# Initialising the value buffers of both layers before their per-chunk fill and their store to DRAM

A Trainium2 kernel in raw Bass, reviewed for correctness before it was run.

## The reference

~~~python
import numpy as np
import jax
import jax.numpy as jnp
def _softmax(x, axis=-1):
    return jax.nn.softmax(x, axis=axis)
def _gelu(x):
    return jax.nn.gelu(x, approximate=True)
def _silu(x):
    return jax.nn.silu(x)
def _sigmoid(x):
    return jax.nn.sigmoid(x)
def _layernorm(x, axis=-1, eps=1e-05):
    m = jnp.mean(x, axis=axis, keepdims=True)
    v = jnp.var(x, axis=axis, keepdims=True)
    return (x - m) / jnp.sqrt(v + eps)
def _scatter_add(tgt, idx, src, axis=0):
    return tgt.at[idx].add(src)
def _segment_sum(src, seg, n):
    return jax.ops.segment_sum(src, seg, n)
kernel_name = 'mk_xattn_ffn_d2_seqx_r8_af0eaa'
def setup_inputs(seed: int=0):
    np.random.seed(seed)
    _w = jnp.asarray
    def _rec_inputs():
        import jax
        import jax.numpy as jnp
        _rk = jax.random.key(seed)
        x = -0.0002928 + 1 * jax.random.normal(jax.random.fold_in(_rk, 1), (4, 256, 128), jnp.float32)
        _lenS = 256 - jax.random.randint(jax.random.fold_in(_rk, 7), (4,), 0, max(1, 256 // 4) + 1, jnp.int32)
        _lenS2 = 1601 - jax.random.randint(jax.random.fold_in(_rk, 8), (4,), 0, max(1, 1601 // 4) + 1, jnp.int32)
        _ctx_1024P = jax.random.normal(jax.random.fold_in(_rk, 11), (4, 16, 128), jnp.float32)
        _ctx_1024c = jax.random.dirichlet(jax.random.fold_in(_rk, 511), 0.3 * jnp.ones((16,), jnp.float32), (4, 1601))
        _ctx_1024t = jnp.einsum('bsk,bkd->bsd', _ctx_1024c, _ctx_1024P)
        _ctx_1024t = _ctx_1024t * jax.lax.rsqrt(jnp.mean(jnp.square(_ctx_1024t)) + 1e-12) * 0.953939
        ctx_1024 = -1.39393e-06 + 0.999914 * (_ctx_1024t + 0.3 * jax.random.normal(jax.random.fold_in(_rk, 611), (4, 1601, 128), jnp.float32))
        _validS = jnp.arange(256)[None, :] < _lenS[:, None]
        _validS2 = jnp.arange(1601)[None, :] < _lenS2[:, None]
        _causal = jnp.tril(jnp.ones((256, 256), dtype=bool))
        mask_Bx1xSxS2_if1 = jnp.where(jnp.ones((4, 1, 256, 1601), dtype=bool), 1, 0).astype(jnp.int32)
        return (x, ctx_1024, mask_Bx1xSxS2_if1)
    x, ctx_1024, mask_Bx1xSxS2_if1 = _rec_inputs()
    def _L0_xattn_setup():
        import jax, jax.numpy as jnp
        import numpy as np
        D_MODEL = 128
        NUM_HEADS = 16
        HEAD_DIM = D_MODEL // NUM_HEADS
        SCALE = HEAD_DIM ** (-0.5)
        BIAS_LEN = 128
        ROPE_BASE = 10000.0
        LN_EPS = 1e-05
        def _layernorm(x, gamma, beta):
            mu = jnp.mean(x, axis=-1, keepdims=True)
            var = jnp.mean(jnp.square(x - mu), axis=-1, keepdims=True)
            return (x - mu) * jax.lax.rsqrt(var + LN_EPS) * gamma + beta
        def _rope(x, cos, sin):
            half = HEAD_DIM // 2
            c = cos[None, None, :, :]
            s = sin[None, None, :, :]
            x_even, x_odd = (x[..., :half], x[..., half:])
            return jnp.concatenate([x_even * c - x_odd * s, x_even * s + x_odd * c], axis=-1)
        def _temporal_bias(L_q, L_kv):
            pos = jnp.arange(BIAS_LEN, dtype=jnp.float32)
            dist = jnp.abs(pos[None, :] - pos[:, None])
            bias = jnp.exp(-dist * 0.1) - dist * 0.05
            if L_q <= BIAS_LEN and L_kv <= BIAS_LEN:
                return bias[:L_q, :L_kv]
            return jax.image.resize(bias, (L_q, L_kv), method='bilinear')
        key = jax.random.key(seed)
        ks = jax.random.split(key, 8)
        B, Lq, Lkv = (8, 64, 64)
        return {'decoder_hidden': jax.random.normal(ks[0], (B, Lq, D_MODEL), jnp.float32), 'encoder_output': jax.random.normal(ks[1], (B, Lkv, D_MODEL), jnp.float32), 'Wqkv': jax.random.normal(ks[2], (3 * D_MODEL, D_MODEL), jnp.float32) * 0.02, 'Wout': jax.random.normal(ks[3], (D_MODEL, D_MODEL), jnp.float32) * 0.02, 'b_out': jnp.zeros((D_MODEL,), jnp.float32), 'Wgate': jax.random.normal(ks[4], (D_MODEL, D_MODEL), jnp.float32) * 0.02, 'b_gate': jnp.zeros((D_MODEL,), jnp.float32), 'gamma': jnp.ones((D_MODEL,), jnp.float32), 'beta': jnp.zeros((D_MODEL,), jnp.float32)}
    _L0_xattn_all = _L0_xattn_setup()
    _L0_xattn_in = {k: v for k, v in _L0_xattn_all.items() if k in ('Wqkv', 'Wout', 'b_out', 'Wgate', 'b_gate', 'gamma', 'beta')}
    del _L0_xattn_all
    def _L0_ffn_setup():
        import jax, jax.numpy as jnp
        import numpy as np
        D_MODEL = 128
        key = jax.random.key(seed)
        k_x, k_w, k_a1, k_a2 = jax.random.split(key, 4)
        x = jax.random.normal(k_x, (4, 256, D_MODEL), dtype=jnp.float32)
        weight = jax.random.normal(k_w, (D_MODEL, D_MODEL), dtype=jnp.float32) * 0.02
        aux_weight1 = jax.random.normal(k_a1, (D_MODEL, D_MODEL), dtype=jnp.float32) * 0.02
        aux_weight2 = jax.random.normal(k_a2, (D_MODEL, D_MODEL), dtype=jnp.float32) * 0.02
        bias = jnp.zeros((D_MODEL,), dtype=jnp.float32)
        return {'x': x, 'weight': weight, 'aux_weight1': aux_weight1, 'aux_weight2': aux_weight2, 'bias': bias}
    _L0_ffn_all = _L0_ffn_setup()
    _L0_ffn_in = {k: v for k, v in _L0_ffn_all.items() if k in ('weight', 'aux_weight1', 'aux_weight2', 'bias')}
    del _L0_ffn_all
    def _L1_xattn_setup():
        import jax, jax.numpy as jnp
        import numpy as np
        H = 16
        key = jax.random.key(seed)
        ks = jax.random.split(key, 11)
        B, S, D = (2, 256, 128)
        scale = 0.02
        return {'query': jax.random.normal(ks[0], (B, S, D), jnp.float32), 'key': jax.random.normal(ks[1], (B, S, D), jnp.float32), 'value': jax.random.normal(ks[2], (B, S, D), jnp.float32), 'mask': jnp.ones((B, 1, S, S), jnp.int32), 'wq': jax.random.normal(ks[3], (D, D), jnp.float32) * scale, 'bq': jax.random.normal(ks[4], (D,), jnp.float32) * scale, 'wk': jax.random.normal(ks[5], (D, D), jnp.float32) * scale, 'bk': jax.random.normal(ks[6], (D,), jnp.float32) * scale, 'wv': jax.random.normal(ks[7], (D, D), jnp.float32) * scale, 'bv': jax.random.normal(ks[8], (D,), jnp.float32) * scale, 'wo': jax.random.normal(ks[9], (D, D), jnp.float32) * scale, 'bo': jax.random.normal(ks[10], (D,), jnp.float32) * scale}
    _L1_xattn_all = _L1_xattn_setup()
    _L1_xattn_in = {k: v for k, v in _L1_xattn_all.items() if k in ('wq', 'bq', 'wk', 'bk', 'wv', 'bv', 'wo', 'bo')}
    del _L1_xattn_all
    def _L1_ffn_setup():
        import jax, jax.numpy as jnp
        import numpy as np
        B, S, D, E, K = (4, 256, 128, 8, 2)
        EPS, W_THRES, TEMP = (0.0001, 0.1, 1.0)
        key = jax.random.key(seed)
        k1, k2, k3, k4, k5 = jax.random.split(key, 5)
        x = jax.random.normal(k1, (B, S, D), dtype=jnp.float32)
        gate_W = jax.random.normal(k2, (D, E), dtype=jnp.float32) * 0.02
        gate_b = jnp.zeros((E,), dtype=jnp.float32)
        expert_W = jax.random.normal(k3, (E, D, D), dtype=jnp.float32) * 0.02
        expert_b = jnp.zeros((E, D), dtype=jnp.float32)
        return {'x': x, 'gate_W': gate_W, 'gate_b': gate_b, 'expert_W': expert_W, 'expert_b': expert_b}
    _L1_ffn_all = _L1_ffn_setup()
    _L1_ffn_in = {k: v for k, v in _L1_ffn_all.items() if k in ('gate_W', 'gate_b', 'expert_W', 'expert_b')}
    del _L1_ffn_all
    return {'x': x, 'ctx_1024': ctx_1024, 'mask_Bx1xSxS2_if1': mask_Bx1xSxS2_if1, 'L0_xattn_Wqkv': _L0_xattn_in['Wqkv'], 'L0_xattn_Wout': _L0_xattn_in['Wout'], 'L0_xattn_b_out': _L0_xattn_in['b_out'], 'L0_xattn_Wgate': _L0_xattn_in['Wgate'], 'L0_xattn_b_gate': _L0_xattn_in['b_gate'], 'L0_xattn_gamma': _L0_xattn_in['gamma'], 'L0_xattn_beta': _L0_xattn_in['beta'], 'L0_ffn_weight': _L0_ffn_in['weight'], 'L0_ffn_aux_weight1': _L0_ffn_in['aux_weight1'], 'L0_ffn_aux_weight2': _L0_ffn_in['aux_weight2'], 'L0_ffn_bias': _L0_ffn_in['bias'], 'L1_xattn_wq': _L1_xattn_in['wq'], 'L1_xattn_bq': _L1_xattn_in['bq'], 'L1_xattn_wk': _L1_xattn_in['wk'], 'L1_xattn_bk': _L1_xattn_in['bk'], 'L1_xattn_wv': _L1_xattn_in['wv'], 'L1_xattn_bv': _L1_xattn_in['bv'], 'L1_xattn_wo': _L1_xattn_in['wo'], 'L1_xattn_bo': _L1_xattn_in['bo'], 'L1_ffn_gate_W': _L1_ffn_in['gate_W'], 'L1_ffn_gate_b': _L1_ffn_in['gate_b'], 'L1_ffn_expert_W': _L1_ffn_in['expert_W'], 'L1_ffn_expert_b': _L1_ffn_in['expert_b']}
def reference(x, ctx_1024, mask_Bx1xSxS2_if1, L0_xattn_Wqkv, L0_xattn_Wout, L0_xattn_b_out, L0_xattn_Wgate, L0_xattn_b_gate, L0_xattn_gamma, L0_xattn_beta, L0_ffn_weight, L0_ffn_aux_weight1, L0_ffn_aux_weight2, L0_ffn_bias, L1_xattn_wq, L1_xattn_bq, L1_xattn_wk, L1_xattn_bk, L1_xattn_wv, L1_xattn_bv, L1_xattn_wo, L1_xattn_bo, L1_ffn_gate_W, L1_ffn_gate_b, L1_ffn_expert_W, L1_ffn_expert_b):
    import jax
    import jax.numpy as jnp
    def _L0_xattn_ref(decoder_hidden, encoder_output, Wqkv, Wout, b_out, Wgate, b_gate, gamma, beta):
        import jax, jax.numpy as jnp
        import numpy as np
        D_MODEL = 128
        NUM_HEADS = 16
        HEAD_DIM = D_MODEL // NUM_HEADS
        SCALE = HEAD_DIM ** (-0.5)
        BIAS_LEN = 128
        ROPE_BASE = 10000.0
        LN_EPS = 1e-05
        def _layernorm(x, gamma, beta):
            mu = jnp.mean(x, axis=-1, keepdims=True)
            var = jnp.mean(jnp.square(x - mu), axis=-1, keepdims=True)
            return (x - mu) * jax.lax.rsqrt(var + LN_EPS) * gamma + beta
        def _rope(x, cos, sin):
            half = HEAD_DIM // 2
            c = cos[None, None, :, :]
            s = sin[None, None, :, :]
            x_even, x_odd = (x[..., :half], x[..., half:])
            return jnp.concatenate([x_even * c - x_odd * s, x_even * s + x_odd * c], axis=-1)
        def _temporal_bias(L_q, L_kv):
            pos = jnp.arange(BIAS_LEN, dtype=jnp.float32)
            dist = jnp.abs(pos[None, :] - pos[:, None])
            bias = jnp.exp(-dist * 0.1) - dist * 0.05
            if L_q <= BIAS_LEN and L_kv <= BIAS_LEN:
                return bias[:L_q, :L_kv]
            return jax.image.resize(bias, (L_q, L_kv), method='bilinear')
        B, L_q, _ = decoder_hidden.shape
        L_kv = encoder_output.shape[1]
        residual = decoder_hidden
        q_in = _layernorm(decoder_hidden, gamma, beta)
        kv_in = _layernorm(encoder_output, gamma, beta)
        q = q_in @ Wqkv[:D_MODEL].T
        k = kv_in @ Wqkv[D_MODEL:2 * D_MODEL].T
        v = kv_in @ Wqkv[2 * D_MODEL:].T
        q = q.reshape(B, L_q, NUM_HEADS, HEAD_DIM).transpose(0, 2, 1, 3)
        k = k.reshape(B, L_kv, NUM_HEADS, HEAD_DIM).transpose(0, 2, 1, 3)
        v = v.reshape(B, L_kv, NUM_HEADS, HEAD_DIM).transpose(0, 2, 1, 3)
        L = max(L_q, L_kv)
        inv_freq = 1.0 / ROPE_BASE ** (jnp.arange(0, HEAD_DIM, 2, dtype=jnp.float32) / HEAD_DIM)
        freqs = jnp.arange(L, dtype=jnp.float32)[:, None] * inv_freq[None, :]
        cos, sin = (jnp.cos(freqs), jnp.sin(freqs))
        q = _rope(q, cos[:L_q], sin[:L_q])
        k = _rope(k, cos[:L_kv], sin[:L_kv])
        scores = jnp.einsum('bhqd,bhkd->bhqk', q, k) * SCALE
        scores = scores + _temporal_bias(L_q, L_kv)[None, None, :, :]
        attn = jax.nn.softmax(scores, axis=-1)
        attended = jnp.einsum('bhqk,bhkd->bhqd', attn, v)
        attended = attended.transpose(0, 2, 1, 3).reshape(B, L_q, D_MODEL)
        attended = attended @ Wout.T + b_out
        gate = jax.nn.sigmoid(attended @ Wgate.T + b_gate)
        output = gate * attended + (1.0 - gate) * residual
        return output
    def _L0_ffn_ref(x, weight, aux_weight1, aux_weight2, bias):
        import jax, jax.numpy as jnp
        import numpy as np
        D_MODEL = 128
        h = jnp.einsum('btc,cd->btd', x, weight)
        h = jnp.einsum('btc,cd->btd', h, aux_weight1)
        h = jnp.einsum('btc,cd->btd', h, aux_weight2)
        return jnp.tanh(h + bias)
    def _L1_xattn_ref(query, key, value, mask, wq, bq, wk, bk, wv, bv, wo, bo):
        import jax, jax.numpy as jnp
        import numpy as np
        H = 16
        B, S, D = query.shape
        dk = D // H
        inv_sqrt_dk = np.float32(1.0 / np.sqrt(dk))
        def proj(x, w, b):
            y = x @ w.T + b
            return y.reshape(B, -1, H, dk).transpose(0, 2, 1, 3)
        q = proj(query, wq, bq)
        k = proj(key, wk, bk)
        v = proj(value, wv, bv)
        scores = jnp.einsum('bhqd,bhkd->bhqk', q, k) * inv_sqrt_dk
        scores = jnp.where(mask == 0, jnp.float32(-1000000000.0), scores)
        attn = jax.nn.softmax(scores, axis=-1)
        out = jnp.einsum('bhqk,bhkd->bhqd', attn, v)
        out = out.transpose(0, 2, 1, 3).reshape(B, S, D)
        return out @ wo.T + bo
    def _L1_ffn_ref(x, gate_W, gate_b, expert_W, expert_b):
        import jax, jax.numpy as jnp
        import numpy as np
        B, S, D, E, K = (4, 256, 128, 8, 2)
        EPS, W_THRES, TEMP = (0.0001, 0.1, 1.0)
        scores = jnp.maximum((x @ gate_W + gate_b) / TEMP, EPS)
        p = jax.nn.softmax(scores, axis=-1)
        _, topk_idx = jax.lax.top_k(p, K)
        topk_mask = jax.nn.one_hot(topk_idx, E, dtype=p.dtype).sum(-2) > 0
        w = jnp.maximum(p, W_THRES)
        w_gather = jnp.take_along_axis(w, topk_idx, axis=-1)
        total = jax.lax.stop_gradient(w_gather.sum(-1, keepdims=True))
        w = w / total
        comb = jnp.where(topk_mask, w, jnp.zeros_like(w))
        y = jnp.einsum('bsd,edf->bsef', x, expert_W) + expert_b
        out = jnp.einsum('bsef,bse->bsf', y, comb) / K
        return out
    x = x + _L0_xattn_ref(_layernorm(x, axis=-1), ctx_1024, L0_xattn_Wqkv, L0_xattn_Wout, L0_xattn_b_out, L0_xattn_Wgate, L0_xattn_b_gate, L0_xattn_gamma, L0_xattn_beta)
    x = x + _L0_ffn_ref(_layernorm(x, axis=-1), L0_ffn_weight, L0_ffn_aux_weight1, L0_ffn_aux_weight2, L0_ffn_bias)
    x = x + _L1_xattn_ref(_layernorm(x, axis=-1), ctx_1024, ctx_1024, mask_Bx1xSxS2_if1, L1_xattn_wq, L1_xattn_bq, L1_xattn_wk, L1_xattn_bk, L1_xattn_wv, L1_xattn_bv, L1_xattn_wo, L1_xattn_bo)
    x = x + _L1_ffn_ref(_layernorm(x, axis=-1), L1_ffn_gate_W, L1_ffn_gate_b, L1_ffn_expert_W, L1_ffn_expert_b)
    return x
_drawn_inputs = setup_inputs
def setup_inputs(seed=0):
    import zlib
    import numpy as np
    out = dict(_drawn_inputs(seed))
    spreads = {'L0_xattn_b_out': (0.0, 0.1),
     'L0_xattn_b_gate': (0.0, 0.397),
     'L0_xattn_gamma': (1.0, 0.6),
     'L0_xattn_beta': (0.0, 0.8),
     'L0_ffn_bias': (0.0, 0.1),
     'L1_ffn_gate_b': (0.0, 0.315),
     'L1_ffn_expert_b': (0.0, 0.344)}
    factors = {'ctx_1024': 3.195,
     'L0_xattn_Wqkv': 5.589,
     'L0_xattn_Wout': 5.748,
     'L0_xattn_Wgate': 8.0,
     'L0_ffn_weight': 6.408,
     'L0_ffn_aux_weight1': 6.254,
     'L0_ffn_aux_weight2': 6.296,
     'L1_xattn_wq': 8.0,
     'L1_xattn_bq': 8.0,
     'L1_xattn_wk': 8.0,
     'L1_xattn_bk': 64.0,
     'L1_xattn_wv': 3.238,
     'L1_xattn_bv': 8.0,
     'L1_xattn_wo': 3.229,
     'L1_xattn_bo': 3.399}
    for name, (base, spread) in spreads.items():
        noise = np.random.default_rng([zlib.crc32(name.encode()), seed]).standard_normal(out[name].shape)
        drawn = base * np.exp(spread * noise) if base else spread * noise
        out[name] = jnp.asarray(drawn.astype(out[name].dtype))
    for name, factor in factors.items():
        out[name] = (out[name] * factor).astype(out[name].dtype)
    return out
~~~

## The kernel before

This version read memory that it had not written, or went out of bounds:

~~~text
RuntimeError: Attempt to read data for sbuf tensor v1 (id: 74) accessed memory that's partially uninitialized
~~~

Parts that the change does not touch are left out, as marked.

~~~python
from contextlib import ExitStack, contextmanager
import concourse.bass as bass
from concourse import mybir
import numpy as np
NB, SQ, SK, D = 4, 256, 1601, 128
H, HD = 16, 8
E = 8
NT = NB * SQ
TS = 124
KT = (SK + TS - 1) // TS
LAST = SK - TS * (KT - 1)
ROWS = SK // KT
SKP = TS * KT
HG = 4
NG = H // HG
BASIS, WIN = 128, 12
TERMS = [(0, 0), (0, 1), (1, 0), (1, 1), (0, 2), (2, 0)]
BIAS_TERMS = [(0, 0), (0, 1), (1, 0), (1, 1), (2, 0)]
BIAS_ROWS = WIN * len(BIAS_TERMS)
HALF, H8 = 64, H // 2
SAMPLE_ROWS = 8 * (HD - 1) + len(TERMS)
SHIFT_ROW = HALF - 2
ONE_SHIFT_ROWS, TWO_SHIFT_ROWS = HALF - 1, HALF
GROUP = [(2 * g, 2 * g + 1, H8 + 2 * g, H8 + 2 * g + 1) for g in range(NG)]
VC = HD + 1
ACC = 4
NEG = -1.0e30
SAMPLE = 64
MARGIN = 40.0
MOST, LEAST = 1.0e36, 1.0e-25
ALU = mybir.AluOpType
ACT = mybir.ActivationFunctionType
AX = mybir.AxisListType
# ... lines 34 to 36 left out
MASK_PIECES = [(c, k, min(k + SK // 2 + 1, SK)) for c in range(2) for k in (0, SK // 2 + 1)]
COLS = [(c, min(512, SK - c)) for c in range(0, SK, 512)]
BF16_ONES = float(np.array([0x3F803F80], np.uint32).view(np.float32)[0])
@contextmanager
def stage(nc, G, carried=()):
    used = list(carried)
    def sem(name):
        used.append(nc.alloc_semaphore(name=f"{name}_again"))
# ... lines 45 to 49 left out
CHUNKS = [(0, 1), (1, 5), (5, 9), (9, KT)]
NC = len(CHUNKS)
CHUNK_KEYS = [(TS * t0, min(TS * t1, SK)) for t0, t1 in CHUNKS]
LOW, HIGH = 6, 7
EPS = 1e-5
KEY_STEPS = [1 + (t1 - t0 + 1) // 2 for t0, t1 in CHUNKS]
COLUMNS = ("b_out", "b_gate", "b_ffn", "bq", "bk", "bv", "bo")
# ... lines 57 to 66 left out
KEY_OFFSETS = (0, 3, 5)
# ... lines 68 to 80 left out
SPREAD_X_AT = ((0, 14), (0, 17))
QUERIES_AT = ((0, 15), (0, 18))
TURN_RSTD_AT = {(0, 22): 1, (1, 6): 2, (2, 6): 3}
CENTRE_X_AT = ((0, 20), (0, 33))
FOLD_AT = ((1, 4), (1, 5))
PICK_AT = 3
LOOKS = {1: (0, 1), 2: (0, 1), NB - 1: (1, 3), NB: (1, 3), NB + 1: (1, 2), NB + 2: (1, 2)}
# ... lines 88 to 97 left out
CENTRE_EXPERTS_AT = (NB, 24)
# ... lines 99 to 101 left out
def main_path(nc, G):
    ps, checks = G["ps"], G["checks"]
    kst, qst, ident, ones_mean = G["k_side"], G["q_side"], G["ident"], G["ones_mean"]
    UB, NJ = KT * NG, 2 * NB
    with ExitStack() as ctx:
        def sb(name, shape, dt=F32):
            return ctx.enter_context(nc.sbuf_tensor(name, shape, dt))
        sems = []
        def sem(name):
            sems.append(nc.alloc_semaphore(name=name))
# ... lines 112 to 114 left out
        p = sb("probs", [128, 4, HG * SQ])
        v = sb("values", [128, 2, KT, H, VC])
        zeros = sb("zeros", [128, 128], BF16)
        mx = sb("sample_max", [128, 2, H])
# ... lines 119 to 143 left out
        XT = 2 * NB
# ... lines 145 to 151 left out
        KW = max(k1 - k0 for k0, k1 in CHUNK_KEYS)
        ka, kb, k1 = sb("k0", [128, 2, KW]), sb("k0_swapped", [128, KW]), sb("k1", [128, 2, KW])
        kp0, kp1 = sb("k0_parts", [128, 2, 3, KW], BF16), sb("k1_parts", [128, 2, 3, KW], BF16)
        v1s = sb("v1", [128, 2, 4, H, VC])
        with ExitStack() as tables:
            k_cos, k_sin = (tables.enter_context(nc.sbuf_tensor(n, [128, SK], F32)) for n in ("k_cos_sb", "k_sin_sb"))
# ... lines 158 to 160 left out
        TT = SQ // 128
# ... lines 162 to 176 left out
        k0_out, k1_out, v1_out = ([sem(f"{a}_out{s}") for s in range(2)] for a in ("k0", "k1", "v1"))
        (ones_set, power_set, stats_set, values_set, x_stats, x_aggr, x_var, x_pow, spread, qa_ps, qa_scaled, xq_ready, rot_a, rot_b,
         q_full, q_hi, q_rest, q_mid, q_lo, plus, w_scaled) = (sem(n) for n in (
            "ones_set", "power_set", "stats_set", "values_set", "x_stats", "x_aggr", "x_var", "x_pow", "x_spread", "qa_ps", "qa_scaled",
            "xq_ready", "q_cosd", "q_sind", "q_full", "q_hi", "q_rest", "q_mid", "q_lo", "residual_added", "w_scaled"))
        (bn_done, aggr_done, var_done, rs_ready, cn_ready, r_spread, k0_full, hi0, rest0, mid0, lo0, rest1, mid1, lo1) = (sem(n) for n in (
# ... lines 183 to 196 left out
        QL = 16 * len(TERMS)
        N_LATE, N_EXPERT = 8, 5
        GATE_STEPS = 18
# ... lines 200 to 209 left out
        def _(pe):
# ... lines 211 to 341 left out
            def values(u):
# ... lines 343 to 352 left out
                for i, h in enumerate(GROUP[g]):
                    last = pe.matmul(ps[32 * i:32 * i + VC, ACC + g // 2, SQ * (g % 2):SQ * (g % 2) + SQ],
                                     v[0:rows, j % 2, t, h, :], p[0:rows, u % 4, SQ * i:SQ * (i + 1)],
                                     start=t == 0 and g % 2 == 0, stop=t == KT - 1, skip_group_check=True)
# ... lines 357 to 544 left out
        def _(sp):
# ... lines 546 to 572 left out
            def place_keys(b, n, which=(0, 1, 2)):
# ... lines 574 to 577 left out
                for part in which:
                    sp.wait_ge((hi0, mid0, lo0)[part], c + 1)
                    for r in range(len(TERMS)):
                        if TERMS[r][1] == part:
                            sp.dma_start(kst[r::HD, b % 2, :, k_0:k_1], kp0[:, s, part, 0:k_1 - k_0]).then_inc(k_in[n], 16)
            def load_queries_of(j):
                if j < NB:
# ... lines 585 to 590 left out
                for r, (part, _) in enumerate(TERMS):
                    sp.dma_start(qst[r::HD, j % 2, :, :], qp[:, part, columns(j % NB)]).then_inc(q_in, 16)
            def load_second(j):
                b = j - NB
# ... lines 595 to 614 left out
                for t in range(TT):
                    if b < NB - 1:
                        sp.wait_ge(seen[HIGH], side.of(HIGH, "expert", b, t))
                    else:
                        sp.wait_ge(y_done, t + 1)
                    at = b * SQ + 128 * t
                    sp.dma_start(G["out"][at:at + 128], y[:, b % 2, t, :]).then_inc(out_sem, 16)
            def load_tables(n):
                k_0, k_1 = CHUNK_KEYS[n] if n < 2 else (CHUNK_KEYS[2][0], SK)
                for dst, src in ((k_cos, "k_cos"), (k_sin, "k_sin")):
                    sp.dma_start(dst[:, k_0:k_1], G[src][:, k_0:k_1]).then_inc(table_in[n], 16)
            def load_bias(n):
                t0, t1 = ((0, 1), (1, 5), (5, KT))[n]
                sp.dma_start(G["bias_w"][:, TS * t0:TS * t1], G["bias_k"][:, TS * t0:TS * t1]).then_inc(bias_in[n], 16)
                sp.dma_start(G["bias_g"][:, t0:t1, :], G["bias_q"][:, t0:t1, :]).then_inc(bias_in[n], 16)
            load_tokens(0)
            sp.dma_start(xtok[:, 0:2, :], G["x_tok"][:, 0:2, :]).then_inc(xtok_in, 16)
            load_turned_chunk(0, 0)
            sp.dma_start(x[:, 0:SQ], G["x_t"][:, 0:SQ]).then_inc(x_in, 16)
            load_tables(0)
            load_turned_chunk(0, 1)
            load_tables(1)
            load_bias(0)
            for n in (2, 3):
                load_turned_chunk(0, n)
            sp.wait_ge(gaps_set, 2)
            place_keys(0, 0)
            load_bias(1)
            load_tables(2)
            place_keys(0, 1, (0, 1))
            load_shift(0)
            place_keys(0, 1, (2,))
            sp.dma_start(xtok[:, 2:XT, :], G["x_tok"][:, 2:XT, :]).then_inc(xtok_rest_in, 16)
            sp.dma_start(x[:, SQ:NT], G["x_t"][:, SQ:NT]).then_inc(xrest_in, 16)
            load_bias(2)
            load_token_rows(1)
            sp.dma_start(G["pick"][:], G["pick_in"]).then_inc(pick_in, 16)
            place_keys(0, 2)
            store_rstd(1)
            load_rstd_tiles(1)
            place_keys(0, 3)
            load_rstd(1)
            load_turned(1)
            load_token_rows(2)
            load_queries_of(1)
            sp.wait_ge(gaps_set, 3)
            place_keys(1, 0)
            for n in late:
                if n != "columns":
                    sp.dma_start(late[n][:], G[n]).then_inc(late_in, 16)
            place_keys(1, 1)
            load_shift(1)
            sp.dma_start(G["q_dram"][0], qp[:]).then_inc(q0_out, 16)
            store_rstd(2)
            load_rstd_tiles(2)
            place_keys(1, 2)
            load_rstd(2)
            load_turned(2)
            place_keys(1, 3)
            load_token_rows(3)
            for j in range(1, NJ - 1):
                load_queries_of(j + 1)
                if j + 1 < NB:
                    for n in range(NC):
                        place_keys(j + 1, n)
                        if j + 2 < NB and n == 2:
                            store_rstd(j + 2)
                            load_rstd_tiles(j + 2)
                    load_shift(j + 1)
                    if j + 2 < NB:
                        load_rstd(j + 2)
                        load_turned(j + 2)
                else:
                    load_second(j + 1)
                    if j == NB - 1:
                        for dst, src in ((ew, G["expert_w"]), (gw, G["gate_w"]), (gbias, G["gate_b"].broadcast_to((128, E))),
                                         (eb, G["expert_b"]), (lower, G["lower_index"])):
                            sp.dma_start(dst[:], src).then_inc(expert_in, 16)
                    if j > NB:
                        store_output(j - NB - 1)
                    load_shift(j + 1)
            store_output(NB - 2)
            store_output(NB - 1)
            sp.wait_ge(out_sem, 16 * TT * NB)
            for s in range(2):
                sp.wait_ge(k0_out[s], 16 * NB * NC // 2)
        @block.gpsimd
        def _(pool):
            def look_at_mask(i):
                if i:
                    pool.wait_ge(mask_seen, i)
                b, (c, k_0, k_1) = i // 4, MASK_PIECES[i % 4]
                pool.dma_start(mask_q[:, 0:k_1 - k_0], G["mask"][b, 128 * c:128 * c + 128, k_0:k_1]).then_inc(mask_in, 16)
            def norm_context(b, n):
                k_0, k_1 = CHUNK_KEYS[n]
                pool.wait_ge(ct_in[n], 16 * (b + 1))
                pool.wait_ge(r_in, 16 * b)
                pool.tensor_tensor(cn[:, k_0:k_1], cn[:, k_0:k_1], ct[:, k_0:k_1], ALU.mult).then_inc(cn_ready, 1)
            def power_of(t0, t1):
                pool.wait_ge(var_done, 1 if t0 == 0 else 2 if t1 < KT else 3)
                pool.tensor_tensor(rs[0:TS, 0, t0:t1], rs[0:TS, 0, t0:t1], power[0:TS, t0:t1], ALU.pow).then_inc(rs_ready, 1)
            def power_of_rows(b):
                pool.wait_ge(var_done, b + 3)
                pool.tensor_tensor(rs_row[0:TS, :], rs_row[0:TS, :], power[0:TS, 0:KT], ALU.pow).then_inc(rs_ready, 1)
            def x_power(n, t0, t1):
                pool.wait_ge(x_var, 2 * n + 2)
                pool.tensor_tensor(rab[:, t0:t1, :].rearrange("p t a -> p (t a)"), rab[:, t0:t1, :].rearrange("p t a -> p (t a)"),
                                   power[:, 0:2 * (t1 - t0)], ALU.pow).then_inc(x_pow, 1)
            def parts(b, n):
                c, s = NC * b + n, n % 2
                w = CHUNK_KEYS[n][1] - CHUNK_KEYS[n][0]
                pool.wait_ge(seen[HIGH], side.of(HIGH, "k1", b, n))
                pool.tensor_tensor(k1[:, s, 0:w], k1[:, s, 0:w], kp1[:, s, 0, 0:w], ALU.subtract).then_inc(rest1, 1)
                pool.wait_ge(seen[LOW], side.of(LOW, "k0", b, n))
                pool.tensor_tensor(ka[:, s, 0:w], ka[:, s, 0:w], kb[:, 0:w], ALU.add).then_inc(k0_full, 1)
                pool.wait_ge(hi0, c + 1)
                pool.tensor_tensor(ka[:, s, 0:w], ka[:, s, 0:w], kp0[:, s, 0, 0:w], ALU.subtract).then_inc(rest0, 1)
                pool.wait_ge(mid1, c + 1)
                pool.tensor_tensor(kp1[:, s, 2, 0:w], k1[:, s, 0:w], kp1[:, s, 1, 0:w], ALU.subtract).then_inc(lo1, 1)
                pool.wait_ge(mid0, c + 1)
                pool.tensor_tensor(kp0[:, s, 2, 0:w], ka[:, s, 0:w], kp0[:, s, 1, 0:w], ALU.subtract).then_inc(lo0, 1)
            def store_keys(b, n):
                c, s = NC * b + n, n % 2
                (t0, t1), (k_0, k_1) = CHUNKS[n], CHUNK_KEYS[n]
                pool.wait_ge(lo0, c + 1)
                pool.dma_start(G["k_dram"][0, b, :, :, k_0:k_1], kp0[:, s, :, 0:k_1 - k_0]).then_inc(k0_out[s], 16)
                bank, _ = last_values(n)
                pool.wait_ge(seen[bank], side.of(bank, "v", b, n))
                pool.dma_start(G["v_dram"][1, b, :, t0:t1], v1s[:, s, 0:t1 - t0]).then_inc(v1_out[s], 16)
                pool.wait_ge(lo1, c + 1)
                pool.dma_start(G["k_dram"][1, b, :, :, k_0:k_1], kp1[:, s, :, 0:k_1 - k_0]).then_inc(k1_out[s], 16)
                if n == NC - 1:
                    pool.dma_start(G["v_dram"][0, b], v[:, b % 2]).then_inc(v0_out, 16)
            def post_power(k):
                if k < 2 * NB:
                    pool.wait_ge(seen[HIGH], side.of(HIGH, "var", k))
                else:
                    pool.wait_ge(e_var, k - 2 * NB + 1)
                pool.tensor_tensor(prs[:], prs[:], power[:, 0:TT], ALU.pow).then_inc(post_pow, 1)
            def query_parts(b):
                cols = columns(b)
                pool.wait_ge(q1_hi, b + 1)
                pool.tensor_tensor(ph[:], ph[:], qp[:, 0, cols], ALU.subtract).then_inc(q1_rest, 1)
                pool.wait_ge(q1_mid, b + 1)
                pool.tensor_tensor(qp[:, 2, cols], ph[:], qp[:, 1, cols], ALU.subtract).then_inc(q1_lo, 1)
            def ones_of_keys(slot, h0, h1):
                pool.memset(kst[:, slot, h0:h1].rearrange("p h k -> p (h k)").bitcast(F32), BF16_ONES).then_inc(gaps_set, 1)
            def load_tokens(n):
                t0, t1 = CHUNKS[n]
                full = min(t1, KT - 1)
                pool.dma_start(tok[0:TS, t0:full, :], G["ctx"][0, TS * t0:TS * full].rearrange("(t p) d -> p t d", p=TS))\
                    .then_inc(tok_in[n], 16)
                if t1 == KT:
                    pool.dma_start(tok[0:LAST, KT - 1, :], G["ctx"][0, SK - LAST:SK]).then_inc(tok_in[n], 16)
            def ones_of_values(slot):
                pool.memset(v[:, slot, :, :, HD:VC].rearrange("p t h c -> p (t h c)"), 1.0).then_inc(values_set, 1)
            def all_parts(n):
                w = CHUNK_KEYS[n][1] - CHUNK_KEYS[n][0]
                pool.wait_ge(seen[LOW], side.of(LOW, "k0", 0, n))
                pool.tensor_tensor(ka[:, n, 0:w], ka[:, n, 0:w], kb[:, 0:w], ALU.add).then_inc(k0_full, 1)
                pool.wait_ge(k0_full, n + 1)
                if n == 0:
                    pool.tensor_copy(kp0[:, n, 0, 0:w], ka[:, n, 0:w]).then_inc(hi0, 1)
                pool.wait_ge(hi0, n + 1)
                pool.tensor_tensor(ka[:, n, 0:w], ka[:, n, 0:w], kp0[:, n, 0, 0:w], ALU.subtract).then_inc(rest0, 1)
                pool.wait_ge(rest0, n + 1)
                if n == 0:
                    pool.tensor_copy(kp0[:, n, 1, 0:w], ka[:, n, 0:w]).then_inc(mid0, 1)
                pool.wait_ge(mid0, n + 1)
                pool.tensor_tensor(kp0[:, n, 2, 0:w], ka[:, n, 0:w], kp0[:, n, 1, 0:w], ALU.subtract).then_inc(lo0, 1)
            def second_parts(n):
                w = CHUNK_KEYS[n][1] - CHUNK_KEYS[n][0]
                pool.wait_ge(seen[HIGH], side.of(HIGH, "k1", 0, n))
                pool.tensor_tensor(k1[:, n, 0:w], k1[:, n, 0:w], kp1[:, n, 0, 0:w], ALU.subtract).then_inc(rest1, 1)
                pool.wait_ge(mid1, n + 1)
                pool.tensor_tensor(kp1[:, n, 2, 0:w], k1[:, n, 0:w], kp1[:, n, 1, 0:w], ALU.subtract).then_inc(lo1, 1)
            load_tokens(1)
            pool.memset(power[:], -0.5).then_inc(power_set, 1)
            pool.memset(qst[:].rearrange("p s h n -> p (s h n)").bitcast(F32), 0.0).then_inc(zero_rows, 1)
            pool.wait_ge(power_set, 1)
            power_of(*CHUNKS[0])
            x_power(0, 0, 2)
            ones_of_keys(0, 0, H8 // 2)
            power_of(*CHUNKS[1])
            ones_of_values(0)
            pool.memset(v1s[:, :, :, :, HD:VC].rearrange("p s t h c -> p (s t) h c"), 1.0).then_inc(values_set, 1)
            for n in (2, 3):
                load_tokens(n)
            all_parts(0)
            pool.memset(zeros[:], 0.0).then_inc(zeroed, 1)
            second_parts(0)
            all_parts(1)
            second_parts(1)
            for n in range(2):
                store_keys(0, n)
            power_of(CHUNKS[2][0], KT)
            ones_of_keys(1, 0, H8)
            ones_of_values(1)
            parts(0, 2)
            store_keys(0, 2)
            x_power(1, 2, XT)
            power_of_rows(1)
            parts(0, 3)
            store_keys(0, 3)
            for b in range(1, NB):
                for n in range(NC):
                    norm_context(b, n)
                if b == 2:
                    look_at_mask(0)
                for n in range(NC):
                    parts(b, n)
                    store_keys(b, n)
                    if b == 1 and n == 1:
                        pool.wait_ge(seen[LOW], side.of(LOW, "xn", 1))
                        pool.tensor_tensor(x[:], x[:], xn[:], ALU.add).then_inc(plus, 1)
                    if b == NB - 1 and n == 1:
                        query_parts(0)
                    if b + 1 < NB and n == 2:
                        power_of_rows(b + 1)
                if b > 1:
                    look_at_mask(b - 1)
                    for k in range(2):
                        post_power(2 * (b - 2) + k)
            query_parts(1)
            for j in range(NB - 1, NJ - 1):
                if j <= NB:
                    for k in range(2):
                        post_power(2 * (j - 1) + k)
                    query_parts(j - 1)
                else:
                    post_power(2 * NB + j - NB - 1)
                for looks in looks_of(j):
                    for i in looks:
                        if i + 1 < 4 * NB:
                            look_at_mask(i + 1)
            post_power(3 * NB - 2)
            post_power(3 * NB - 1)
        @block.scalar
        def _(act):
            def exp(u):
                rows = rows_of(u % UB // NG)
                act.wait_ge(scores_ready, u + 1)
                if u >= 4:
                    act.wait_ge(probs_used, u - 3)
                s = 2 * (u % 2)
                act.activation(p[0:rows, u % 4, :], ps[0:rows, s:s + 2, :].rearrange("p a n -> p (a n)"), ACT.Exp)\
                   .then_inc(probs_ready, 1)
            def gate(b, k):
                if k == 0:
                    act.wait_ge(made[HIGH], side.of(HIGH, "z", b))
                    act.activation(pg[:], ps[:, HIGH, 0:SQ], ACT.Tanh, bias=half_bz[:, 0:1], scale=0.5).then_inc(seen[HIGH], 1)
                elif k == 4:
                    if b:
                        act.wait_ge(q1_lo, b)
                    act.wait_ge(made[HIGH], side.of(HIGH, "ffn", b))
                    act.activation(ph[:], ps[:, HIGH, 0:SQ], ACT.Tanh, bias=col["b_ffn"]).then_inc(seen[HIGH], 1)
            def gate_exps(b):
                act.wait_ge(gate_step, GATE_STEPS * b + 3)
                act.activation(ep[:], es[:], ACT.Exp).then_inc(gate_exp, 1)
            def second_keys(b, n):
                c, s = NC * b + n, n % 2
                w = CHUNK_KEYS[n][1] - CHUNK_KEYS[n][0]
                if c == 0:
                    act.wait_ge(cols_in, 16)
                if c >= 2:
                    act.wait_ge(lo1, c - 1)
                    act.wait_ge(k1_out[s], 16 * (c // 2))
                act.wait_ge(made[HIGH], side.of(HIGH, "k1", b, n))
                act.activation(k1[:, s, 0:w], ps[:, HIGH, 0:w], ACT.Identity, bias=col["bk"])
                act.activation(kp1[:, s, 0, 0:w], ps[:, HIGH, 0:w], ACT.Identity, bias=col["bk"]).then_inc(seen[HIGH], 1)
            def middle_of_second(b, n):
                c, s = NC * b + n, n % 2
                w = CHUNK_KEYS[n][1] - CHUNK_KEYS[n][0]
                act.wait_ge(rest1, c + 1)
                act.activation(kp1[:, s, 1, 0:w], k1[:, s, 0:w], ACT.Copy).then_inc(mid1, 1)
            def high_of_first(n):
                w = CHUNK_KEYS[n][1] - CHUNK_KEYS[n][0]
                act.wait_ge(k0_full, n + 1)
                act.activation(kp0[:, n, 0, 0:w], ka[:, n, 0:w], ACT.Copy).then_inc(hi0, 1)
            def middle_of_first(n):
                w = CHUNK_KEYS[n][1] - CHUNK_KEYS[n][0]
                act.wait_ge(rest0, n + 1)
                act.activation(kp0[:, n, 1, 0:w], ka[:, n, 0:w], ACT.Copy).then_inc(mid0, 1)
            def high_queries(k):
                cols = slice(0, SQ) if k == 0 else slice(SQ, NT)
                act.wait_ge(q_full, (1, 3)[k])
                act.activation(qp[:, 0, cols], q[:, cols], ACT.Copy).then_inc(q_hi, 1)
            def middle_queries(k):
                cols = slice(0, SQ) if k == 0 else slice(SQ, NT)
                act.wait_ge(q_rest, k + 1)
                act.activation(qp[:, 1, cols], q[:, cols], ACT.Copy).then_inc(q_mid, 1)
            def place_first_queries(part):
                for r in range(len(TERMS)):
                    if TERMS[r][0] == part:
                        act.dma_start(qst[r::HD, 0, :, :], qp[:, part, columns(0)]).then_inc(q_in, 16)
            for dst, src in ((gb, "L0_gb"), (w0, "w0")):
                act.dma_start(dst[:], G[src]).then_inc(w0_in, 16)
            act.dma_start(centre[:], G["centre"]).then_inc(centre_in, 16)
            act.dma_start(ident[:], G["ident_in"]).then_inc(ident_in, 16)
            act.dma_start(wvg[:], G["wvg"]).then_inc(beta_in, 16)
            for dst, src in ((q_cos, "q_cos"), (q_sin, "q_sin")):
                act.dma_start(dst[:], G[src]).then_inc(q_tab_in, 16)
            for dst, src in ((wk1[:], "L1_wk"), (w0c[:, 4, :], "L1_wv")):
                act.dma_start(dst, G[src]).then_inc(wk1_in, 16)
            act.dma_start(late["columns"][:], G["columns"]).then_inc(cols_in, 16)
            act.preload_act_table(ACT.Exp)
            act.wait_ge(made[LOW], side.of(LOW, "weights"))
            act.activation(w0c[:, 0:4, :].rearrange("p i d -> p (i d)"), ps[:, LOW, :], ACT.Copy).then_inc(seen[LOW], 1)
            second_keys(0, 0)
            high_queries(0)
            act.wait_ge(zero_rows, 1)
            act.wait_ge(q_hi, 1)
            place_first_queries(0)
            middle_queries(0)
            act.wait_ge(q_mid, 1)
            place_first_queries(1)
            middle_of_second(0, 0)
            act.wait_ge(q_lo, 1)
            place_first_queries(2)
            high_of_first(1)
            middle_of_first(1)
            second_keys(0, 1)
            middle_of_second(0, 1)
            for u in range(NJ * UB):
                exp(u)
                j, i = u // UB, u % UB
                for lag, part in ((2, second_keys), (6, middle_of_second)):
                    key = keys_at(*divmod(u - lag, UB))
                    if key is not None and key[2] == 0:
                        part(*key[:2])
                if (j, i - 4) == QUERIES_AT[1]:
                    high_queries(1)
                if (j, i - 6) == QUERIES_AT[1]:
                    middle_queries(1)
                if gate_at(j, i - 3) in (0, 4):
                    gate(j - 1, gate_at(j, i - 3))
                if expert_at(j, i - 7) == 1:
                    gate_exps(j - 5)
            gate_exps(NB - 1)
            act.wait_ge(gate_step, GATE_STEPS * NB)
            for e in range(E):
# ... lines 956 to 959 left out
        def _(dve):
# ... lines 961 to 1094 left out
            def both_values(b, n, k):
                c, s = NC * b + n, n % 2
                t0, t1 = CHUNKS[n]
                if k == 0:
                    if c >= 2:
                        dve.wait_ge(v1_out[s], 16 * (c // 2))
                    else:
                        dve.wait_ge(values_set, 2)
                    if n == 0 and b == 1:
                        dve.wait_ge(values_set, 3)
                    if n == 0 and b > 1:
                        dve.wait_ge(probs_used, UB * (b - 1))
# ... lines 1107 to 1113 left out
                for p0, p1 in pieces:
                    r, nt = rows_of(p1 - 1), p1 - p0
                    at = 2 * D * (p0 - a0)
                    both = ps[0:r, bank, at:at + 2 * D * nt].rearrange("p (t l h d) -> p t l h d", l=2, h=H, d=HD)
                    dve.tensor_tensor(v[0:r, b % 2, p0:p1, :, 0:HD], both[:, :, 0],
                                      rs[0:r, b % 2, p0:p1].unsqueeze(2).unsqueeze(3).broadcast_to((r, nt, H, HD)), ALU.mult)
                    last = dve.tensor_copy(v1s[0:r, s, p0 - t0:p1 - t0, :, 0:HD], both[:, :, 1])
                last.then_inc(seen[bank], 1)
            def keys(b, n):
# ... lines 1123 to 1220 left out
            def second_queries(b):
                dve.wait_ge(made[HIGH], side.of(HIGH, "q1", b))
                dve.tensor_scalar(ph[:], ps[:, HIGH, 0:SQ], col["bq"], float(np.float32(1.0 / np.sqrt(HD))), ALU.add, ALU.mult)\
                   .then_inc(seen[HIGH], 1)
            def query_parts(b):
# ... lines 1226 to 1474 left out
def load_keys(eng, G, layer, b, slot, done, terms=range(len(TERMS))):
    kd = G["k_dram"][layer, b].rearrange("(i h) s k -> i s h k", h=H8)
    for n in terms:
        eng.dma_start(G["k_side"][n::HD, slot, :, 0:SK], kd[:, TERMS[n][1]]).then_inc(done, 16)
def layer_norm_x(nc, G, tag, src, dst):
    ps, ones_mean = G["ps"], G["ones_mean"]
    HALF, PER = NT // 2, NT // 256
    with ExitStack() as ctx:
        sq = ctx.enter_context(nc.sbuf_tensor(f"ln_sq_{tag}", [128, NT], F32))
        rstd = ctx.enter_context(nc.sbuf_tensor(f"ln_rstd_{tag}", [128, 2 * PER], F32))
# ... lines 1485 to 1554 left out
def queries_again(nc, G, xn):
    ps = G["ps"]
    with ExitStack() as ctx:
        q = ctx.enter_context(nc.sbuf_tensor("q_full_redo", [128, NT], F32))
        qp = ctx.enter_context(nc.sbuf_tensor("q_parts_redo", [128, 3, NT], BF16))
# ... lines 1560 to 1581 left out
        def _(dve):
            for n in range(2):
                dve.wait_ge(q_ready, n + 1)
                dve.tensor_scalar(q[:, half(n)], ps[:, n, :], G["later"]["bq"], float(np.float32(1.0 / np.sqrt(HD))),
                                  ALU.add, ALU.mult).then_inc(q_full, 1)
            for n in range(2):
# ... lines 1588 to 1592 left out
def attention_full_maximum(nc, G, layer, att):
    ps = G["ps"]
    bias = layer == 0
    with ExitStack() as ctx:
        def sb(name, shape, dt=F32):
            return ctx.enter_context(nc.sbuf_tensor(f"{name}_redo{layer}", shape, dt))
# ... lines 1599 to 1601 left out
        p = sb("probs", [128, NG, HG * SQ])
        v = sb("values", [128, KT, H, VC])
        vfix = sb("v_tile", [128, 2, H, 32])
        zeros = sb("zeros", [128, 128], BF16)
# ... lines 1606 to 1631 left out
        TB = KT * NG
        block = ctx.enter_context(nc.Block())
        @block.sync
        def _(sp):
            sp.wait_ge(init, n_init)
            def batch(b, prefetch):
                sp.wait_ge(zero_rows, b + 1)
                for n, (qpart, _) in enumerate(TERMS):
                    qd = G["q_dram"][layer].rearrange("(i h) s (b n) -> i s b h n", h=H8, n=SQ)[:, qpart, b]
                    for half in range(2):
                        sp.dma_start(qst[HALF * half + n:HALF * half + HALF:HD, half, :, :], qd[HD * half:HD * half + HD])\
                          .then_inc(q_in, 16)
                sp.dma_start(v[:, 0:KT - 1], G["v_dram"][layer, b][:, 0:KT - 1]).then_inc(v_in, 16)
# ... lines 1645 to 1664 left out
        def _(pool):
# ... lines 1666 to 1668 left out
            with pool.Fori(0, NB) as b:
                with pool.Fori(0, KT // 2) as i:
                    for s in range(2):
                        pool.wait_ge(v_in, 32 * (b + 1))
                        pool.wait_ge(probs_used, NG * KT * b + NG)
                        pool.wait_ge(probs_used, NG * (KT * b + 2 * i + s) + 1)
                        pool.tensor_copy(vfix[:, s:s + 1, :, 0:VC], v[:, bass.ds(2 * i + s, 1), :, :])\
                            .then_inc(v_tile, 1)
                pool.wait_ge(probs_used, NG * (KT * b + KT - 1))
                pool.sem_inc(v_slot_free, 1)
                pool.tensor_copy(vfix[0:LAST, 0, :, 0:VC], v[0:LAST, KT - 1, :, :]).then_inc(v_tile, 1)
        @block.scalar
        def _(act):
# ... lines 1682 to 1700 left out
        def _(pe):
# ... lines 1702 to 1749 left out
            with pe.Fori(0, NB) as b:
# ... lines 1751 to 1789 left out
                if not bias:
                    for t in range(KT):
                        rows = TS if t < KT - 1 else LAST
                        last = pe.matmul(ps[0:1, 3, 0:D], ones_mean[0:rows, 0:1], v[0:rows, t, :, 0:HD],
                                         start=t == 0, stop=t == KT - 1)
                    last.then_inc(vsum_turned, 1)
# ... lines 1796 to 1885 left out
def gate_output(nc, G, x, xn, att):
    ps = G["ps"]
    with ExitStack() as ctx:
        o = ctx.enter_context(nc.sbuf_tensor("attended_again", [128, NT], F32))
        g = ctx.enter_context(nc.sbuf_tensor("gate_again", [128, NT], F32))
        L = G["later"]
        hb = ctx.enter_context(nc.sbuf_tensor("half_b_gate_again", [128, 1], F32))
# ... lines 1893 to 1934 left out
def three_linear_tanh(nc, G, x, xn):
    ps = G["ps"]
    with ExitStack() as ctx:
        h = [ctx.enter_context(nc.sbuf_tensor(f"hidden{n}", [128, NT], F32)) for n in range(3)]
# ... lines 1939 to 1967 left out
def project_output(nc, G, x, att):
    ps = G["ps"]
    with ExitStack() as ctx:
        L = G["later"]
# ... lines 1972 to 1987 left out
def experts(nc, G, x, xn, ew):
    ps = G["ps"]
    TT = NT // 128
    with ExitStack() as ctx:
        def sb(name, shape, dt=F32):
            return ctx.enter_context(nc.sbuf_tensor(f"{name}_again", shape, dt))
# ... lines 1994 to 2121 left out
def all_again(nc, G):
    with ExitStack() as ctx:
        def sb(name, shape, dt=F32):
            return ctx.enter_context(nc.sbuf_tensor(f"{name}_again", shape, dt))
# ... lines 2126 to 2152 left out
def program(nc, G):
    with ExitStack() as ctx:
        def sb(name, shape, dt=F32):
            return ctx.enter_context(nc.sbuf_tensor(name, shape, dt))
        G["ps"] = ctx.enter_context(nc.psum_tensor("ps", [128, 8, 512], F32))
# ... lines 2158 to 2163 left out
        G["redo"] = sb("redo", [1, 1], I32)
        G["ident"], G["pick"] = sb("ident", [128, 128]), sb("pick", [128, 2, HG * HD])
        G["beta_cols"] = sb("beta_products", [128, 5])
        main_path(nc, G)
# ... lines 2168 to 2170 left out
def side_order():
    return np.arange(D).reshape(2, H8, HD).transpose(0, 2, 1).reshape(D)
def group_order():
    return (np.array(GROUP).reshape(H)[:, None] * HD + np.arange(HD)).reshape(D)
def shape_constants():
    def bf16(a):
# ... lines 2177 to 2206 left out
    bias_q, bias_k = bias_q.reshape(128, KT, SQ), bias_k.reshape(128, SKP)
    half = HD // 2
    inv = (1.0 / 10000.0 ** (np.arange(0, HD, 2, dtype=np.float32) / np.float32(HD))).astype(np.float32)
    ang = (np.arange(SK, dtype=np.float32)[:, None] * inv[None, :]).astype(np.float64)
    cos = np.tile(np.concatenate([np.cos(ang), np.cos(ang)], 1), (1, H)).T[side_order()]
    sin = np.tile(np.concatenate([-np.sin(ang), np.sin(ang)], 1), (1, H)).T[side_order()]
    scale = HD ** -0.5
    pick = np.zeros((128, 2, HG * HD), np.float32)
    for j in range(HG):
        for d in range(HD):
            pick[32 * j + d, 0, j * HD + d] = 1.0
            pick[32 * j + HD, 1, j * HD + d] = 1.0
    lower = (np.arange(E)[None, :] < np.arange(E)[:, None]).astype(np.float32)
    return {
# ... lines 2221 to 2227 left out
def lay_out(v):
    side, group = side_order(), group_order()
    swap = np.arange(D).reshape(H, 2, HD // 2)[:, ::-1].reshape(D)[side]
    wqkv = v["L0_xattn_Wqkv"]
    col = lambda a: a.reshape(-1, 1)
# ... lines 2233 to 2249 left out
def kernel(**inputs):
# ... lines 2251 to 2255 left out
    G = {k: nc.dram_tensor(f"in_{k}", a.shape, mybir.dt.from_np(a.dtype), kind="ExternalInput").ap()
# ... lines 2257 to 2259 left out
    G["out"] = nc.dram_tensor("out", (NT, D), F32, kind="ExternalOutput").ap()
    G["k_dram"] = nc.dram_tensor("k_scratch", (2, NB, 128, 3, SK), BF16).ap()
    G["q_dram"] = nc.dram_tensor("q_scratch", (2, 128, 3, NT), BF16).ap()
    G["v_dram"] = nc.dram_tensor("v_scratch", (2, NB, 128, KT, H, VC), F32).ap()
    G["r_dram"] = nc.dram_tensor("r_scratch", (NB, SKP), F32).ap()
# ... lines 2265 to 2268 left out
~~~

## The change

The value tiles of both attention layers are kept with a column of ones after each head's eight values, so that one matmul gives both the weighted sum and the softmax denominator. GpSimd now sets each whole slot of `v`, and the whole of `v1s`, to 1.0 in one contiguous memset. VectorE then writes the projected values over the first eight columns of the rows in use, and the ones column stays as set. Every partition that the later stores to `v_dram` read therefore holds defined data.

~~~diff
--- before.py
+++ after.py
@@ -766,9 +766,9 @@
                     .then_inc(tok_in[n], 16)
                 if t1 == KT:
                     pool.dma_start(tok[0:LAST, KT - 1, :], G["ctx"][0, SK - LAST:SK]).then_inc(tok_in[n], 16)
             def ones_of_values(slot):
-                pool.memset(v[:, slot, :, :, HD:VC].rearrange("p t h c -> p (t h c)"), 1.0).then_inc(values_set, 1)
+                pool.memset(v[:, slot].rearrange("p t h c -> p (t h c)"), 1.0).then_inc(values_set, 1)
             def all_parts(n):
                 w = CHUNK_KEYS[n][1] - CHUNK_KEYS[n][0]
                 pool.wait_ge(seen[LOW], side.of(LOW, "k0", 0, n))
                 pool.tensor_tensor(ka[:, n, 0:w], ka[:, n, 0:w], kb[:, 0:w], ALU.add).then_inc(k0_full, 1)
@@ -796,9 +796,9 @@
             x_power(0, 0, 2)
             ones_of_keys(0, 0, H8 // 2)
             power_of(*CHUNKS[1])
             ones_of_values(0)
-            pool.memset(v1s[:, :, :, :, HD:VC].rearrange("p s t h c -> p (s t) h c"), 1.0).then_inc(values_set, 1)
+            pool.memset(v1s[:].rearrange("p s t h c -> p (s t h c)"), 1.0).then_inc(values_set, 1)
             for n in (2, 3):
                 load_tokens(n)
             all_parts(0)
             pool.memset(zeros[:], 0.0).then_inc(zeroed, 1)
~~~

## The check

The check is the build for the chip, then a run in the instruction-level simulator with its race detector on. The run must end, and the outputs must be finite and agree with the reference within bounds. The ways it can end:

A. it passes
B. a data race: two accesses to the same memory (SBUF, PSUM or DRAM) that nothing orders, a PSUM bank conflict among them
C. a semaphore race: a wait that different increments can meet, or an increment or clear that is not ordered with a wait and can change what the wait sees
D. deadlock or hang: instructions wait on each other for ever, whether the build finds the cycle, the simulator stops, or the run times out
E. NaN or inf turns up in an output or on the way
F. wrong values: finite, but they differ from the reference by more than the check allows
G. a read of memory that was never written or still holds another tile's data, or an access out of bounds
H. the build refuses the kernel: no space, an operand or instruction that the hardware rules do not allow, or a check of the builder such as low-precision accumulation
I. the chip stops the program with an error

## The review, before the run

**What the change must cure.** `KT` is 13, `TS` is 124 and `LAST` is 113. `both_values` writes `v1s[0:r, s, ...]` and `v[0:r, b % 2, ...]` with r = 124 or 113. `store_keys` reads all 128 partitions: `v1s[:, s, 0:t1 - t0]` and, at the last chunk, `v[:, b % 2]`. Before the change, partitions 124 to 127 of columns 0:HD were still unwritten in either buffer at these stores. In tile 12 of `v` this held from partition 113 on. Both memsets now cover every byte of those reads. Slot 1 of `v` is covered by `ones_of_values(1)`.

**New overlap of the memsets with VectorE writes.** The old memsets touched only column HD, which VectorE never writes. The new ones cover columns 0:HD as well, so order now decides the values.
- `values_set` rises to 1 (`v` slot 0), 2 (`v1s`) and 3 (`v` slot 1). All three increments come from GpSimd in program order.
- For c < 2, `both_values` runs `dve.wait_ge(values_set, 2)` at k == 0. The first VectorE write to `v` slot 0 or to either `v1s` slot therefore follows both memsets.
- Chunks 2 and 3 of batch 0 follow in VectorE order.
- For b == 1 and n == 0, `dve.wait_ge(values_set, 3)` precedes the first write to slot 1.
- No memset of these buffers recurs inside the batch loop, so nothing is wiped later.

**Memset against store.** The DMA is issued by GpSimd after `pool.wait_ge(seen[bank], side.of(bank, "v", b, n))`. VectorE raises that semaphore only after it has waited on `values_set`. The idle partitions are thus ordered memset, VectorE, store. Slot 1 is ordered the same way through the wait for 3.

**TensorE reads.** `v[0:rows, j % 2, t, h, :]` includes the ones column. VectorE still writes only `0:HD`, so column HD stays 1.0. The ordering through VectorE's `seen` is the same as before.

**Reuse.** Later chunks of `v1s` wait on `v1_out[s]` for 16 * (c // 2). Each s receives one 16-count store per second chunk, so the count fits. The shorter last tile leaves rows 113 to 123 of tile index 3 in slot 1 with earlier finite values. Main-path matmuls read `0:rows` only. Reuse of `v` slot 0 at b = 2 waits on `probs_used`; its wait for the store is in omitted lines that the change leaves alone.

**Deadlock.** No wait or increment is added, removed or moved. GpSimd only works longer: 1872 elements per slot instead of 208, and 1152 for `v1s` instead of 128.

**Shapes and legality.** `v[:, slot]` is one contiguous run of 13·16·9 fp32 elements, and `v1s[:]` one of 2·4·16·9. Both groupings are plain merges. GpSimd writes SBUF, and no PSUM is involved. No allocation changes.

**Numerics.** The filler 1.0 is finite, and it lies in rows that the main-path matmuls exclude.

**Least trusted place.** The earlier version stopped at the first stores of `v1s`, so later stages had not been exercised by that run. Examples are `power_of(CHUNKS[2][0], KT)`, which reads `rs[0:TS, ...]` including rows 113 to 123 of the last tile, the `r_scratch` round trip, and the second layer's loads from `v_dram`. The initialisation of the first two lies in omitted lines; names such as `stats_set` suggest that it exists. `gaps_set` is raised by GpSimd for both slots, and its other increment is not shown. The wait for 2 is safe only if that other increment precedes GpSimd's second one. GpSimd's own dependence on chunk 0 and 1 results makes this likely.

Chances: A 77%, B 5%, C 3%, D 3%, E 1%, F 3%, G 6%, H 1%, I 1%.

Forecast: A.

## The result

The version passed the check.

## Why

The version before the change stopped with "Attempt to read data for sbuf tensor v1 (id: 74) accessed memory that's partially uninitialized". The only shown read of `v1s` is the store `v1s[:, s, 0:t1 - t0]`, which takes all 128 partitions. VectorE writes `v1s[0:r, s, ...]` with r = 124, or 113 for the last tile. The old memset wrote only column `HD`, so columns 0 to 7 of partitions 124 to 127 were never written. That is an inference from the code, and it fits the message's word "partially".

The store `v[:, b % 2]` had the same hole. In tile 12 of `v` it was larger, because partitions 113 to 127 were unwritten there. The passing run had both memsets widened. A run with only one of them widened was not run.

The cure brought a new risk. The old memset and VectorE wrote disjoint columns, so their order could not change a value. The new memset covers columns 0 to 7 as well and must come first. Three places keep it so.

- **Slot 0 of `v` and both slots of `v1s`.** For c < 2, VectorE runs `dve.wait_ge(values_set, 2)`. GpSimd raises the semaphore once after the memset of `v` slot 0 and once after that of `v1s`. The third increment cannot stand in for either. `ones_of_values(1)` comes after `store_keys(0, 0)` and `store_keys(0, 1)`, and each of these waits on `side.of(bank, "v", b, n)`, which VectorE raises only after its wait for 2.
- **Slot 1 of `v`.** The first write at b = 1, n = 0 waits on `dve.wait_ge(values_set, 3)`, which needs all three memsets. No shown line clears a slot again inside the batch loop.
- **The stores.** GpSimd waits on VectorE's `seen` before it issues the DMA. Memset, values and store thus form one chain, also for partitions that VectorE never touches.

A wait for 1 in place of 2 would have let the `v1s` memset overlap or overwrite the projected values of chunk 0. A call of `ones_of_values` per batch, with no new wait, could have wiped values in use. Defined data in partitions 124 to 127 alone would have left columns 0 to 7 of rows 113 to 123 of tile 12 in `v` unwritten, and the store of `v` would have read them. None of these was run.

Reuse of `v1s` is unchanged. With s = n % 2, c = 2 waits for 16 on `v1_out[0]`, c = 3 for 16 on `v1_out[1]` and c = 4 for 32 on `v1_out[0]`. Each semaphore gains 16 per store, so each wait covers the slot's previous store.

The filler does not reach the shown main-path sums. The matmul in `values` reads `v[0:rows, j % 2, t, h, :]` (the line that sets `rows` there is left out; it is taken to be the rows in use, as in `exp`), VectorE writes only `0:HD`, and the ones column stays 1.0.

The evidence leaves some things open. The other increment of `gaps_set`, the waits on `v0_out` and the arithmetic of `side.of` lie in lines left out above; the pass covers them only as run. The output does not show whether the redo functions, such as `attention_full_maximum`, were executed. There `vfix` copies all 128 partitions of tiles 0 to 11 of the reloaded values, and only `0:LAST` of tile 12, so the filler in partitions 124 to 127 matters to that path as well.

## On a chip

A simulator pass does not measure the cost on the chip: each `v` memset grows from 208 to 1872 elements per partition, and the first stands in front of `load_tokens(2)` and `all_parts(0)` on GpSimd's queue. The Trainium skill's page "GPSIMD Engine Reference" says that GpSimd shares its SBUF interfaces with VectorE, so some VectorE work may wait longer; that rests on the page and the code, and no run above timed it.

## The review in hindsight

The forecast was right. The deciding step was "The new ones cover columns 0:HD as well, so order now decides the values", followed by matching the waits for 2 and 3 against three increments in GpSimd's program order. It also compared the memset's extent with the full 128-partition stores and found rows 113 to 127 of tile 12, so it judged the cure by bytes.

One step was right but brief. For `values_set` it relied on the program order of one engine's increments. The printed code gives a further ground why the third memset cannot meet the wait for 2: `store_keys(0, 0)` and `store_keys(0, 1)` come before `ones_of_values(1)` and wait on VectorE's `seen`.

Its sentence "The earlier version stopped at the first stores of `v1s`" is an inference, since the tool message names the tensor and no trip. The place it trusted least, initialisation in later stages, caused no failure in this run. The `gaps_set` doubt could not be closed from the printed lines, and the review said so.

## What to carry to other kernels

When a store or copy reads all 128 partitions of a buffer, compare that extent with the rows every writer covers, the short last tile included. When an initialising memset is widened over bytes that another engine also writes, order begins to matter where it did not before. Count each increment of the guarding semaphore, and check that a later increment cannot meet an earlier wait.
